# A change to a kernel

A Trainium2 kernel in raw Bass. Each change is traced through the code before it is run; then its result is given, and at the end why.

## The inputs

The reference program's inputs, by name, type and shape:

~~~text
x: float32 [32, 64, 256]
cond_64: float32 [32, 64]
mask_BxS_bf1: bool [32, 64]
L0_cond_g_norm: float32 [256]
L0_cond_Wq: float32 [256, 1024]
L0_cond_Wkv: float32 [256, 128]
L0_cond_q_scale: float32 [64]
L0_cond_k_scale: float32 [64]
L0_cond_null_attn_bias: float32 [16]
L0_cond_w0: float32 [1, 256]
L0_cond_b0: float32 [256]
L0_cond_g0: float32 [256]
L0_cond_w1: float32 [256, 256]
L0_cond_b1: float32 [256]
L0_cond_g1: float32 [256]
L0_cond_w2: float32 [256, 16]
L0_cond_b2: float32 [16]
L0_cond_Wout: float32 [1024, 256]
L0_cond_g_out: float32 [256]
L0_attn_Wq: float32 [256, 256]
L0_attn_Wk: float32 [256, 256]
L0_attn_Wv: float32 [256, 256]
L0_attn_Wo: float32 [256, 256]
L0_attn_decay_logit: float32 []
L0_attn_out_scale: float32 []
L0_cond2_wt: float32 [8, 256]
L0_cond2_wg: float32 [8, 64]
L0_cond2_w_gate: float32 [8, 256, 128]
L0_cond2_w_up: float32 [8, 256, 128]
L0_cond2_w_down: float32 [8, 128, 256]
L0_cond2_sw_gate: float32 [256, 256]
L0_cond2_sw_up: float32 [256, 256]
L0_cond2_sw_down: float32 [256, 256]
L0_ffn_W1: float32 [256, 1024]
L0_ffn_b1: float32 [1024]
L0_ffn_W2: float32 [1024, 256]
L0_ffn_b2: float32 [256]
~~~

## The kernel

This version passes the check below. Parts that the changes do not touch are left out, as marked.

~~~python
import concourse.bass as bass
from concourse import mybir
from contextlib import ExitStack
F32 = mybir.dt.float32
F32R = mybir.dt.float32r
U32 = mybir.dt.uint32
U8 = mybir.dt.uint8
ALU = mybir.AluOpType
ACT = mybir.ActivationFunctionType
AX_X = mybir.AxisListType.X
P = 128
B, S, D = 32, 64, 256
T = B * S
NT = T // P
KD = D // P
H, DH = 16, 64
HP = H // 2
NK = S + 1
QKV = H * DH + 2 * DH
NB3 = 3
QB = QKV // NB3
QH = QB // DH
PB = QH // 2
E, M = 8, 128
NS = 2
U = NS + E
INTER = 1024
FB = INTER // P
G = 4
GT = T // G
TG = GT // P
SB = GT // S
BIG = 1.5e38
EPS = 1e-5
BANK = 512
def adaln_attention_ffn(nc, a, out):
    ctx = ExitStack()
    with ctx:
        def sb(name, shape, dt=F32, scope=ctx):
            return scope.enter_context(nc.sbuf_tensor(name, shape, dt))
        xs = sb("xs", [P, NT, D])
        ident = sb("ident", [P, P])
# ... lines 43 to 60 left out
            def s1(name, shape, dt=F32):
                return sb(name, shape, dt, first)
# ... lines 63 to 113 left out
                def s2(name, shape, dt=F32):
                    return sb(name, shape, dt, early2)
# ... lines 116 to 171 left out
        bank = [ctx.enter_context(nc.psum_tensor(f"bank{i}", [P, BANK], F32)) for i in range(8)]
        rel_dram = nc.dram_tensor("rel_scratch", (H, S, S), F32, kind="Internal")
        sems = {}
        for n in """ld_x0 ld_x1 ld_qkv ld_out ld_att ld_mlp ld_cols ld_mask ld_null ld_late st_rel ld_bias ld_u ld_f st_out
# ... lines 176 to 185 left out
            sems[n] = ctx.enter_context(nc.semaphore("s_" + n))
        def wait(e, name, count):
            if not isinstance(count, int) or count > 0:
                e.wait_ge(sems[name], count)
        def settle(e):
            e.memset(carrier[:, :], 0.0)
        def dma_wait(e, name, n):
            e.wait_ge(sems[name], 16 * n)
        def done(ins, name):
            ins.then_inc(sems[name], 1)
        def load(e, dst, src, name):
            e.dma_start(dst, src).then_inc(sems[name], 16)
        def chain(e, own):
            counts = {}
            def link(ins, name=own):
                counts[name] = counts.get(name, 0) + 1
                done(ins, name)
                e.wait_ge(sems[name], counts[name])
            return link
        GN, GO, KSC, QSC, DLG, OSC, NKC, NSS, NRN, KQS, LNV, LNR, POS, GOS, NKK, NX, MXN, ABX, EXA, LNA, LND, EX1 = (
            0, 2, 4, 5, 6, 7, 8, 9, 10, 11, 12, 13, 14, 15, 17, 18, 19, 20, 21, 22, 23, 24)
        def col(c, n=P):
            return colsc[0:n, c:c + 1]
        FIRST_I, LAST_I = -2, NT + 2
        STEADY0, STEADY1 = 4, NT - 3
        PAIRS = (STEADY1 - STEADY0 + 1) // 2
        def pipeline(e, body, extra=None):
            def edge(i):
                body(i, i % 2, lambda off: 0 <= i + off < NT)
            for i in range(FIRST_I, STEADY0):
                edge(i)
            with e.Fori(0, PAIRS) as r:
                for half_step in range(2):
                    body(2 * r + (STEADY0 + half_step), (STEADY0 + half_step) % 2, lambda off: True)
                if extra is not None:
                    extra(r)
            for i in range(STEADY0 + 2 * PAIRS, LAST_I + 1):
                edge(i)
        def groups(e, body):
            body(0)
            with e.Fori(1, G) as g:
                body(g)
        def span(lo, n):
            return slice(lo, lo + n) if isinstance(lo, int) else bass.ds(lo, n)
        def at_tile(t3, i):
            if isinstance(i, int):
                return t3[:, i, :]
            return t3[:, bass.ds(i, 1), :].rearrange("p o d -> p (o d)")
        def split_passes(e, dst, stat, mov, start, stop, **kw):
            e.matmul(dst, stat[0], mov[0], start=start, stop=False, **kw)
            e.matmul(dst, stat[0], mov[1], start=False, stop=False, **kw)
            return e.matmul(dst, stat[1], mov[0], start=False, stop=stop, **kw)
        RV_EXP = 3
        RV_PER_GROUP = RV_EXP + 14
        def round_unit(e, g, u):
            n, par = U * g + u, u % 2
            wait(e, "hw", n + 1)
            if u >= 2:
                wait(e, "down_t", n - 1)
            wait(e, "f2_t", FB * g)
            done(e.activation(hh[:, par, :], hw[:, par, :], ACT.Copy), "hh")
        block = ctx.enter_context(nc.Block())
        @block.sync
        def _(e):
            x_v = a["x"].rearrange("(t two) s d -> (two s) t d", two=2)
            def kp(name):
                return a[name].rearrange("(k p) n -> p k n", p=P)
            def row(name, n):
                return a[name].rearrange("(o d) -> o d", o=1).to_broadcast([n, a[name].shape[0]])
# ... lines 255 to 293 left out
            def load_unit(gv, uv, dv, x):
                for n, v in enumerate((gv, uv)):
                    load(e, stage[:, n * D:(n + 1) * D].rearrange("p (k e m) -> p k e m", k=KD, e=1), v[:, :, x, :], "ld_u")
                load(e, stage[:, 2 * D:3 * D].rearrange("p (e n) -> p e n", e=1), dv[:, x, :], "ld_u")
# ... lines 298 to 300 left out
            with e.Fori(0, E) as x:
                wait(e, "unit", x + NS)
                load_unit(gate_e, up_e, down_e, bass.ds(x, 1))
            wait(e, "x1", NT)
            wait(e, "unit", U)
            for c in range(KD):
# ... lines 307 to 310 left out
            def group(g):
                wait(e, "obuf", 2 * g + 2)
                load(e, out_v[:, span(g * TG, TG), :], obuf[:, :, :], "st_out")
# ... lines 314 to 316 left out
        def _(e):
            link = chain(e, "pc")
            def diagonal(t, pattern, base, cm):
                return e.affine_select(out=t, in_=t, compare_op=ALU.not_equal, fill=1.0, base=base,
                                       pattern=pattern, channel_multiplier=cm)
# ... lines 322 to 338 left out
            with nc.allow_non_contiguous_dma(reason="small columns"):
                def column(c, src, lo=0, n=P):
                    load(e, colsc[lo:lo + n, c:c + 1], src, "ld_cols")
                def vec(name):
                    return a[name].rearrange("(p o) -> p o", o=1)
# ... lines 344 to 364 left out
            dma_wait(e, "ld_null", H + 2)
            link(e.tensor_copy(bias[:, :, S:NK], nullb[:, :].rearrange("p (h o) -> p h o", o=1)))
            wait(e, "a_decay", 1)
            link(e.affine_select(out=decay[:, :], in_=decay[:, :], compare_op=ALU.is_gt, fill=0.0, base=0,
                                 pattern=[[-1, P]], channel_multiplier=1))
            link(e.memset(decay[S:P, 0:S], 0.0), "p_dec")
            selr = biasm[0:2 * E, :, :].rearrange("p h k -> p (h k)")[:, 0:E * P].rearrange("p (e c) -> p e c", e=E)
            link(e.memset(selr, 0.0))
            link(diagonal(selr, [[-1, E], [0, P]], 0, 1))
# ... lines 374 to 376 left out
            for b in range(2):
                for r in range(2):
                    last = e.tensor_copy(kblk[r * DH:(r + 1) * DH, b, r * NK + S:r * NK + S + 1],
                                         colsc[r * DH:(r + 1) * DH, NKK:NKK + 1])
            link(last, "p_nkk")
            dma_wait(e, "ld_bias", 2)
# ... lines 383 to 387 left out
            def split_unit(u):
                e.wait_ge(sems["ld_u"], 48 * (u + 1))
                dst_h, dst_l = at_tile(wu_h, u), at_tile(wu_l, u)
                done(e.tensor_tensor(dst_h, stage[:, :], ones[:, :].to_broadcast([P, 3 * D]), ALU.mult), "unit_h")
                wait(e, "unit_h", u + 1)
                done(e.tensor_tensor(dst_l, stage[:, :], dst_h.bitcast(F32), ALU.subtract), "unit")
                wait(e, "unit", u + 1)
            for u in range(NS):
                split_unit(u)
            def body(i, par, live):
                if live(0):
                    wait(e, "kT", i + 1)
                    wait(e, "sim_t", NB3 * i)
                    wait(e, "rn", i + 1)
                    for b in range(2):
                        for r in range(2):
                            last = e.tensor_tensor(kblk[r * DH:(r + 1) * DH, b, r * NK:r * NK + S],
                                                   kT[r * DH:(r + 1) * DH, b * S:(b + 1) * S],
                                                   colsc[r * DH:(r + 1) * DH, KQS:KQS + 1].to_broadcast([DH, S]), ALU.mult)
                    done(last, "kblk")
                    wait(e, "kblk", i + 1)
                if live(-2):
                    wait(e, "ln2_ve", i - 1)
                    wait(e, "zn", i - 2)
                    done(e.tensor_tensor(rs2[:, :], ve2[:, :], half[:, 0:1], ALU.pow), "ln2_rs")
                if live(1):
                    wait(e, "sim", i + 1)
                    done(e.tensor_tensor(biasm[:, :, :], bias[:, :, :],
                                         (mneg[:, i + 1:i + 2, :] if isinstance(i, int) else mneg[:, bass.ds(i + 1, 1), :])
                                         .to_broadcast([P, H, NK]), ALU.add), "biasm")
                if live(2):
                    wait(e, "ln1_ve", i + 3)
                    wait(e, "xn", i + 2)
                    done(e.tensor_tensor(rs1[:, :], ve1[:, :], half[:, 0:1], ALU.pow), "ln1_rs")
                if live(1):
                    wait(e, "ss_c", i + 2)
                    wait(e, "qn", i + 1)
                    done(e.tensor_tensor(rn[:, :], sc[:, :], half[:, :], ALU.pow), "rn")
            pipeline(e, body, extra=lambda r: split_unit(r + NS))
            for u in range(NS + PAIRS, U):
                split_unit(u)
            wait(e, "x1", NT)
            def group(g):
                wait(e, "xg", g + 1)
                wait(e, "obuf", 2 * g)
                done(e.tensor_tensor(xb[:, :, :], xg[:, :, :], b2r[:, :].rearrange("p (o d) -> p o d", o=1)
                                     .to_broadcast([P, TG, D]), ALU.add), "xb")
                for u in range(U):
                    wait(e, "hh", U * g + u + 1)
                    done(e.tensor_tensor(hl[:, u % 2, :], hw[:, u % 2, :], hh[:, u % 2, :].bitcast(F32), ALU.subtract), "hl")
                for j in range(FB):
                    wait(e, "fh", FB * g + j + 1)
                    done(e.tensor_tensor(hl[:, j % 2, :], hw[:, j % 2, :], hh[:, j % 2, :].bitcast(F32), ALU.subtract), "fl")
            groups(e, group)
        @block.scalar
        def _(e):
# ... lines 444 to 450 left out
            for n in range(2):
                wait(e, "v_hn", n + 1)
                link(e.activation(h1[:, :], h0[:, :], ACT.Silu), "a_sil")
                if n == 0:
                    for k in range(KD):
                        wait(e, "v_rawqkv", k + 1)
                        link(e.activation(wqkv_h[:, k, :], raw_qkv[:, k, :], ACT.Copy), "a_qkvh")
                    dma_wait(e, "ld_out", 1)
                    link(e.activation(wout_h[:, :, :], raw_out[:, :, :], ACT.Copy), "a_wouth")
            wait(e, "v_wvof", 1)
            link(e.activation(wvo_h[:, :, :], wvo_f[:, :, :], ACT.Copy), "a_wvoh")
            wait(e, "t_nvw", 1)
            link(e.activation(nvw[:, :], bank[6][0:H, 0:D], ACT.Copy), "a_nvw")
            dma_wait(e, "ld_late", KD + 4)
            link(e.activation(wt_h[:, :, :], wt_raw[:, :, :], ACT.Copy), "a_wth")
            def body(i, par, live):
                if live(0):
                    wait(e, "sim_t", NB3 * i)
                    for c in range(2):
                        wait(e, "qT_t", 2 * i + c + 1)
                        done(e.activation(qT[:, 4 * c:4 * c + 4, :], bank[4 + c][:, :].rearrange("p (b t) -> p b t", b=4), ACT.Copy), "qT")
                if live(1):
                    wait(e, "xnT", i + 2)
                    wait(e, "qkv", NB3 * (i + 1))
                    done(e.activation(xnT_h[:, :, :], bank[0][:, 0:D].rearrange("p (k t) -> p k t", k=KD), ACT.Copy), "xnT_h")
                if live(-3):
                    wait(e, "rt_t", i - 2)
                    wait(e, "vo_t", i - 3)
                    done(e.activation(rT_h[:, :, :], bank[7][:, 0:D].rearrange("p (k t) -> p k t", k=KD), ACT.Copy), "rT_h")
                if live(-1):
                    wait(e, "av_t", 2 * (i - 1))
                    for c in range(2):
                        wait(e, "pT_t", 2 * (i - 1) + c + 1)
                        done(e.activation(pT_h[:, 4 * c:4 * c + 4, :], bank[4 + c][:, :].rearrange("p (b t) -> p b t", b=4), ACT.Copy), "pT_h")
                    wait(e, "pnT_t", i)
                    wait(e, "wo_t", i - 1)
                    done(e.activation(pnT[:, :], bank[0][0:H, 0:P], ACT.Copy), "pnT")
                if live(-2):
                    wait(e, "znT_t", i - 1)
                    wait(e, "sc_t", i - 2)
                    done(e.activation(znT[:, :, :], bank[0][:, 0:D].rearrange("p (k t) -> p k t", k=KD), ACT.Copy), "znT")
                if live(0):
                    wait(e, "simc", i + 1)
                    wait(e, "pr", i)
                    done(e.activation(pe[:, :, :], sim[:, :, :], ACT.Exp), "pe")
                if live(1):
                    wait(e, "ss", i + 1)
                    for c in range(NB3):
                        wait(e, "qkv", NB3 * (i + 1) + c + 1)
                        n = min(QH, H + 1 - QH * c)
                        done(e.activation(sq[:, QH * c:QH * c + n, :], bank[1 + c][:, 0:n * DH].rearrange("p (h d) -> p h d", d=DH),
                                          ACT.Square), "sq")
                if live(-1):
                    wait(e, "wo_t", i - 1)
                    for b in range(2):
                        wait(e, "av_t", 2 * (i - 1) + b + 1)
                        done(e.activation(oT_h[:, :, b * S:(b + 1) * S], bank[6 + b][:, :].rearrange("p (c t) -> p c t", c=HP), ACT.Copy), "oT_h")
                if live(1):
                    wait(e, "av_t", 2 * i)
                    wait(e, "qkv", NB3 * (i + 2))
                    for b, r in ((0, 0), (0, 1), (1, 0), (1, 1)):
                        last = e.activation(vblk_h[r * DH:(r + 1) * DH, 1 - par, b, r * DH:(r + 1) * DH],
                                            bank[NB3][b * S:(b + 1) * S, QB - DH:QB], ACT.Copy)
                    done(last, "v_h")
                if live(-2):
                    wait(e, "uT_t", i - 1)
                    done(e.activation(uT[:, :, :], bank[5][:, 0:D].rearrange("p (k t) -> p k t", k=KD), ACT.Copy), "uT")
            pipeline(e, body)
            dma_wait(e, "ld_f", 4)
            for c in range(4):
                dst = w1_h[:, c, :] if c < KD else w2_h[:, (c - KD) * 4:(c - KD) * 4 + 4, :].rearrange("p k n -> p (k n)")
                done(e.activation(dst, fstage[:, c, :], ACT.Copy), "f_h")
            def group(g):
                wait(e, "up_t", U * g)
                for k in range(KD):
                    wait(e, "x1T_t", KD * g + k + 1)
                    done(e.activation(x1T_h[:, k, :], bank[k][:, :], ACT.Copy), "x1T_h")
                for u in range(U):
                    n = U * g + u
                    if u == NS:
# ... lines 531 to 533 left out
                        wait(e, "wb_t", E * g)
                        done(e.activation(wT[:, :], bank[3][0:2 * E, :], ACT.Copy), "wT")
                    wait(e, "gate_t", n + 1)
                    wait(e, "lk", n)
                    done(e.activation(gs[:, :], bank[4 + u % 2][:, :], ACT.Copy), "gs")
                    if u > 0:
                        round_unit(e, g, u - 1)
                round_unit(e, g, U - 1)
                wait(e, "f1_t", FB * g)
                for k in range(KD):
                    wait(e, "down_t", U * g + U)
                    done(e.activation(yT_h[:, k, :], bank[k][:, :], ACT.Copy), "yT_h")
                for j in range(FB):
                    wait(e, "fr", FB * g + j + 1)
# ... lines 548 to 553 left out
        def _(e):
            link = chain(e, "vc")
            def subtract(dst, full, upper, name):
                done(e.tensor_tensor(dst, full, upper.bitcast(F32), ALU.subtract), name)
            dma_wait(e, "ld_cols", 2 * KD + 8)
# ... lines 559 to 612 left out
            wait(e, "a_wvoh", 1)
            link(e.tensor_tensor(wvo_l[:, :, :], wvo_f[:, :, :], wvo_h[:, :, :].bitcast(F32), ALU.subtract), "v_wvo")
            wait(e, "a_wth", 1)
            link(e.tensor_tensor(wt_l[:, :, :], wt_raw[:, :, :], wt_h[:, :, :].bitcast(F32), ALU.subtract), "v_wtl")
            def layer_norm_stats(src, n, t, st, m, ve_ready, ve, rs_taken):
                done(e.bn_stats(st6[:, n, :], src), st)
                wait(e, st, t + 1)
                settle(e)
                done(e.bn_aggr(mv[:, n, :], st6[:, n, :]), m)
                wait(e, m, t + 1)
                wait(e, rs_taken, t)
                done(e.tensor_scalar(ve[:, :], mv[:, n, 1:2], EPS, None, ALU.add), ve_ready)
            def body(i, par, live):
                if live(0):
                    wait(e, "kT_t", i + 1)
                    wait(e, "kblk", i)
                    done(e.tensor_copy(kT[:, :], bank[0][:, 0:P]), "kT")
                if live(-2):
                    wait(e, "wo_t", i - 1)
                    layer_norm_stats(bank[6][:, 0:D], 1, i - 2, "st2", "mv2", "ln2_ve", ve2, "ln2_rs")
                if live(1):
                    wait(e, "xnT_h", i + 2)
                    subtract(xnT_l[:, :, :], bank[0][:, 0:D].rearrange("p (k t) -> p k t", k=KD), xnT_h[:, :, :], "xnT_l")
                if live(-3):
                    wait(e, "sc_t", i - 2)
                    wait(e, "rt_t", i - 3)
                    done(e.scalar_tensor_tensor(at[:, :], bank[7][:, 0:P], D ** -0.5, decay[:, :], ALU.mult, ALU.mult), "at")
                if live(-2):
                    wait(e, "ln2_rs", i - 1)
                    wait(e, "rt_t", i - 3)
                    done(e.tensor_scalar(zn[:, par, :], bank[6][:, 0:D], mv[:, 1, 0:1], rs2[:, 0:1], ALU.subtract, ALU.mult), "zn")
                if live(0):
                    wait(e, "biasm", i + 1)
                    wait(e, "pe", i)
                    for c in range(NB3):
                        n = min(QH, H - QH * c)
                        wait(e, "sim_t", NB3 * i + c + 1)
                        last = e.tensor_tensor(sim[:, QH * c:QH * c + n, :], bank[1 + c][:, 0:n * NK].rearrange("p (h k) -> p h k", k=NK),
                                               biasm[:, QH * c:QH * c + n, :], ALU.add)
                    done(last, "sim")
                    wait(e, "sim", i + 1)
                    done(e.reduce_max(mx[:, :], sim[:, :, :], AX_X), "mx")
                if live(-3):
                    wait(e, "rT_h", i - 2)
                    subtract(rT_l[:, :, :], bank[7][:, 0:D].rearrange("p (k t) -> p k t", k=KD), rT_h[:, :, :], "rT_l")
                if live(0):
                    wait(e, "mx", i + 1)
                    done(e.tensor_tensor(sim[:, :, :], sim[:, :, :], mx[:, :].rearrange("p (h o) -> p h o", o=1).to_broadcast([P, H, NK]),
                                         ALU.subtract), "simc")
                if live(-1):
                    for c in range(2):
                        wait(e, "pT_h", 2 * (i - 1) + c + 1)
                        subtract(pT_l[:, 4 * c:4 * c + 4, :], bank[4 + c][:, :].rearrange("p (b t) -> p b t", b=4),
                                 pT_h[:, 4 * c:4 * c + 4, :], "pT_l")
                if live(0):
                    wait(e, "pe", i + 1)
                    done(e.reduce_sum(den[:, :], pe[:, :, :], AX_X), "den")
                    wait(e, "den", i + 1)
                    done(e.reciprocal(rden[:, :], den[:, :]), "rden")
                    wait(e, "rden", i + 1)
                    wait(e, "pnT_t", i)
                    for lo, n, dst in ((0, S, pr[:, 0:H * S]), (S, 1, pr[:, H * S:H * NK])):
                        last = e.tensor_tensor(dst.rearrange("p (h k) -> p h k", h=H), pe[:, :, lo:lo + n],
                                               rden[:, :].rearrange("p (h o) -> p h o", o=1).to_broadcast([P, H, n]), ALU.mult)
                    done(last, "pr")
                if live(1):
                    wait(e, "sq", NB3 * (i + 2))
                    done(e.reduce_sum(ss[:, :], sq[:, :, :], AX_X), "ss")
                    wait(e, "ss", i + 2)
                    wait(e, "rn", i + 1)
                    done(e.tensor_scalar(sc[:, :], ss[:, :], 1e-24, None, ALU.max), "ss_c")
                if live(2):
                    if isinstance(i, int) and i + 2 < 4:
                        dma_wait(e, "ld_x0", 1)
                    elif isinstance(i, int):
                        dma_wait(e, "ld_x1", 1)
                    wait(e, "xn", i + 2)
                    layer_norm_stats(at_tile(xs, i + 2), 0, i + 2, "st1", "mv1", "ln1_ve", ve1, "ln1_rs")
                if live(-1):
                    for b in range(2):
                        wait(e, "oT_h", 2 * (i - 1) + b + 1)
                        subtract(oT_l[:, :, b * S:(b + 1) * S], bank[6 + b][:, :].rearrange("p (c t) -> p c t", c=HP),
                                 oT_h[:, :, b * S:(b + 1) * S], "oT_l")
                if live(1):
                    wait(e, "rn", i + 2)
                    wait(e, "kT_t", i + 1)
                    wait(e, "v_h", i + 2)
                    done(e.tensor_scalar(kn2[:, :, :], bank[NB3][:, QB - 2 * DH:QB - DH].rearrange("p (o d) -> p o d", o=1).to_broadcast([P, 2, DH]),
                                         rn[:, H:H + 1], None, ALU.mult), "kn2")
                    wait(e, "qT_t", 2 * (i + 1))
                    for c in range(NB3):
                        n = min(QH, H - QH * c)
                        last = e.tensor_tensor(qn[:, QH * c:QH * c + n, :], bank[1 + c][:, 0:n * DH].rearrange("p (h d) -> p h d", d=DH),
                                               rn[:, QH * c:QH * c + n].rearrange("p (h o) -> p h o", o=1).to_broadcast([P, n, DH]), ALU.mult)
                    done(last, "qn")
                    wait(e, "v_h", i + 2)
                    for b, r in ((0, 0), (0, 1), (1, 0), (1, 1)):
                        at_b = (slice(r * DH, (r + 1) * DH), 1 - par, b, slice(r * DH, (r + 1) * DH))
                        last = e.tensor_tensor(vblk_l[at_b], bank[NB3][b * S:(b + 1) * S, QB - DH:QB], vblk_h[at_b].bitcast(F32), ALU.subtract)
                    done(last, "vblk")
                if live(-3):
                    wait(e, "vo_t", i - 2)
                    done(e.tensor_tensor(at_tile(xs, i - 3), bank[4][:, 0:D], at_tile(xs, i - 3), ALU.add), "x1")
                if live(2):
                    wait(e, "ln1_rs", i + 3)
                    wait(e, "xnT", i + 2)
                    done(e.tensor_scalar(xn[:, :], at_tile(xs, i + 2), mv[:, 0, 0:1], rs1[:, 0:1], ALU.subtract, ALU.mult), "xn")
            pipeline(e, body)
            wait(e, "x1", NT)
            for c in range(4):
                wait(e, "f_h", c + 1)
                pick = (lambda w1, w2: w1[:, c, :] if c < KD else w2[:, (c - KD) * 4:(c - KD) * 4 + 4, :].rearrange("p k n -> p (k n)"))
                subtract(pick(w1_l, w2_l), fstage[:, c, :], pick(w1_h, w2_h), "f_l")
            def group(g):
                wait(e, "x1T_t", KD * g)
                wait(e, "xb", g)
                done(e.tensor_copy(xg[:, :, :], xs[:, span(g * TG, TG), :]), "xg")
                for k in range(KD):
                    wait(e, "x1T_h", KD * g + k + 1)
                    subtract(x1T_l[:, k, :], bank[k][:, :], x1T_h[:, k, :], "x1T_l")
                wait(e, "lg_t", g + 1)
                done(e.tensor_scalar(lgT[:, :], bank[2][0:E, :], 0.5, None, ALU.mult), "lgT")
                def unit(u):
                    n = U * g + u
                    par = u % 2
                    wait(e, "gs", n + 1)
                    wait(e, "hw", n)
                    done(e.scalar_tensor_tensor(lk[:, :], gs[:, :], 0.01, gs[:, :], ALU.mult, ALU.max), "lk")
                    wait(e, "lk", n + 1)
                    wait(e, "up_t", n + 1)
                    if u >= 2:
                        wait(e, "hl", n - 1)
                    else:
                        wait(e, "hl", n)
                        wait(e, "fl", FB * g)
                    if u < NS:
                        done(e.tensor_tensor(hw[:, par, :], lk[:, :], bank[6 + par][:, :], ALU.mult), "hw")
                    else:
                        done(e.tensor_tensor(hu[:, :], lk[:, :], bank[6 + par][:, :], ALU.mult), "hu")
                        wait(e, "hu", E * g + u - NS + 1)
                        wait(e, "wb_t", E * g + u - NS + 1)
# ... lines 754 to 757 left out
                def rlink(ins):
                    step[0] += 1
                    done(ins, "rv")
                    wait(e, "rv", RV_PER_GROUP * g + step[0])
                def over_experts(t):
                    return t[:, :].rearrange("p (t o) -> p t o", o=1).to_broadcast([P, TG, E])
# ... lines 764 to 815 left out
        def _(e):
            wait(e, "p_const", 1)
            dma_wait(e, "ld_mlp", 8)
            for n in range(2):
                wait(e, "a_sil", n + 1)
                for k in range(KD):
                    last = e.transpose(bank[0][:, k * DH:(k + 1) * DH], h1[:, k * P:(k + 1) * P], ident[0:DH, 0:DH])
                done(last, "t_hT")
                wait(e, "v_hT", n + 1)
# ... lines 825 to 827 left out
            wait(e, "v_lin", 2)
            done(e.transpose(bank[0][0:H, 0:DH], relp[:, :], ident[0:DH, 0:DH]), "t_rel")
            dma_wait(e, "ld_att", 5)
            for k in range(KD):
                for j in range(KD):
                    last = e.transpose(bank[5][:, k * D + j * P:k * D + (j + 1) * P], raw_att[:, 3, j, k * P:(k + 1) * P], ident[:, :])
            done(last, "t_woT")
            for i in range(KD):
# ... lines 836 to 844 left out
            dma_wait(e, "ld_out", 1)
            for c in range(HP):
                last = e.matmul(bank[6][0:H, 0:D], nvsel[:, c, :], raw_out[:, c, :], start=c == 0, stop=c == HP - 1)
            done(last, "t_nvw")
            wait(e, "v_wvof", 1)
            wait(e, "v_mqk", KD)
            wait(e, "a_nvw", 1)
            wait(e, "v_rel", 1)
            def body(i, par, live):
                if live(0):
                    wait(e, "kn2", i + 1)
                    wait(e, "znT", i - 2)
                    done(e.transpose(bank[0][:, 0:P], kn2[:, :, :].rearrange("p a d -> p (a d)"), ident[:, :]), "kT_t")
                    wait(e, "qn", i + 1)
                    wait(e, "x1", i - 3)
                    wait(e, "uT", i - 2)
                    for c in range(2):
                        for j in range(4):
                            h = 8 * c + 2 * j
                            last = e.transpose(bank[4 + c][:, j * P:(j + 1) * P], qn[:, h:h + 2, :].rearrange("p h d -> p (h d)"), ident[:, :])
                        done(last, "qT_t")
                if live(-2):
                    wait(e, "oT_l", 2 * (i - 1))
                    wait(e, "pnT", i - 1)
                    for c in range(HP):
                        split_passes(e, bank[6][:, 0:D], (oT_h[:, c, :], oT_l[:, c, :]), (wout_h[:, c, :], wout_l[:, c, :]), c == 0, False)
                    done(e.matmul(bank[6][:, 0:D], pnT[:, :], nvw[:, :], start=False, stop=True), "wo_t")
                if live(1):
                    wait(e, "xn", i + 2)
                    wait(e, "kT", i + 1)
                    for k in range(KD):
                        last = e.transpose(bank[0][:, k * P:(k + 1) * P], xn[:, k * P:(k + 1) * P], ident[:, :])
                    done(last, "xnT")
                if live(-3):
                    wait(e, "uT", i - 2)
                    wait(e, "oT_l", 2 * (i - 1) if live(-2) else 2 * NT)
                    for k in range(KD):
                        last = e.matmul(bank[7][:, 0:P], znT[:, k, :], uT[:, k, :], start=k == 0, stop=k == KD - 1)
                    done(last, "sc_t")
                if live(0):
                    wait(e, "kblk", i + 1)
                    wait(e, "qT", 2 * (i + 1))
                    wait(e, "vblk", i + 1)
                    for c in range(HP):
                        for b in range(2):
                            last = e.matmul(bank[1 + c // PB][b * S:(b + 1) * S, (c % PB) * 2 * NK:(c % PB + 1) * 2 * NK],
                                            qT[:, c, b * S:(b + 1) * S], kblk[:, b, :], start=True, stop=True)
                        if c % PB == PB - 1 or c == HP - 1:
                            done(last, "sim_t")
                if live(-3):
                    wait(e, "at", i - 2)
                    for k in range(KD):
                        last = e.matmul(bank[7][:, k * P:(k + 1) * P], zn[:, 1 - par, k * P:(k + 1) * P], at[:, :], start=True, stop=True)
                    done(last, "rt_t")
                if live(-1):
                    wait(e, "pr", i)
                    wait(e, "qT", 2 * (i + 1) if live(0) else 2 * NT)
                    wait(e, "xnT_l", i + 2 if live(1) else NT)
                    for c in range(2):
                        for j in range(4):
                            h = 8 * c + 2 * j
                            last = e.transpose(bank[4 + c][:, j * P:(j + 1) * P], pr[:, h * S:(h + 2) * S], ident[:, :])
                        done(last, "pT_t")
                    done(e.transpose(bank[0][0:H, 0:P], pr[:, H * S:H * NK], ident[:, :]), "pnT_t")
                if live(1):
                    wait(e, "xnT_l", i + 2)
                    wait(e, "sim", i + 1)
                    for c in range(NB3):
                        for k in range(KD):
                            last = split_passes(e, bank[1 + c][:, 0:QB], (xnT_h[:, k, :], xnT_l[:, k, :]),
                                                (wqkv_h[:, k, c * QB:(c + 1) * QB], wqkv_l[:, k, c * QB:(c + 1) * QB]), k == 0, k == KD - 1)
                        done(last, "qkv")
                if live(-2):
                    wait(e, "zn", i - 1)
                    wait(e, "pnT", i if live(-1) else NT)
                    wait(e, "xnT_l", i + 2 if live(1) else NT)
                    for k in range(KD):
                        last = e.transpose(bank[0][:, k * P:(k + 1) * P], zn[:, par, k * P:(k + 1) * P], ident[:, :])
                    done(last, "znT_t")
                if live(-1):
                    wait(e, "pT_l", 2 * i)
                    wait(e, "vblk", i)
                    wait(e, "zn", i - 1)
                    wait(e, "rT_l", i - 2)
                    for b in range(2):
                        last = split_passes(e, bank[6 + b][:, :], (vblk_h[:, 1 - par, b, :], vblk_l[:, 1 - par, b, :]),
                                            (pT_h[:, :, b * S:(b + 1) * S], pT_l[:, :, b * S:(b + 1) * S]), True, True)
                        done(last, "av_t")
                if live(-3):
                    wait(e, "rT_l", i - 2)
                    wait(e, "pT_l", 2 * i if live(-1) else 2 * NT)
                    for k in range(KD):
                        last = split_passes(e, bank[4][:, 0:D], (rT_h[:, k, :], rT_l[:, k, :]), (wvo_h[:, k, :], wvo_l[:, k, :]), k == 0, k == KD - 1)
                    done(last, "vo_t")
                if live(-2):
                    wait(e, "znT", i - 1)
                    wait(e, "pT_l", 2 * i if live(-1) else 2 * NT)
                    for j in range(KD):
                        for k in range(KD):
                            last = e.matmul(bank[5][:, j * P:(j + 1) * P], mqk[:, k, j * P:(j + 1) * P], znT[:, k, :], start=k == 0, stop=k == KD - 1)
                    done(last, "uT_t")
            wait(e, "v_wvo", 1)
# ... lines 947 to 952 left out
            wait(e, "v_wtl", 1)
            wait(e, "x1", NT)
            def group(g):
                wait(e, "xg", g + 1)
                wait(e, "yT_l", KD * g)
                for k in range(KD):
                    for t in range(TG):
                        last = e.transpose(bank[k][:, t * P:(t + 1) * P], xg[:, t, k * P:(k + 1) * P], ident[:, :])
                    done(last, "x1T_t")
                wait(e, "x1T_l", KD * (g + 1))
                x_parts = [(x1T_h[:, k, :], x1T_l[:, k, :]) for k in range(KD)]
                wait(e, "hw", U * g)
                for k in range(KD):
                    split_passes(e, bank[2][:, :], (wt_h[:, k, :], wt_l[:, k, :]), x_parts[k], k == 0, False)
                done(e.matmul(bank[2][:, :], wgT[:, :], condT[:, span(g * SB, SB)].rearrange("c (s o) -> c s o", o=1).to_broadcast([DH, SB, S]),
                              start=False, stop=True), "lg_t")
                def gate_up(u):
                    n = U * g + u
# ... lines 971 to 985 left out
                def down(u):
                    wait(e, "hl", U * g + u + 1)
                    for k in range(KD):
                        w = slice(2 * D + k * P, 2 * D + (k + 1) * P)
                        last = split_passes(e, bank[k][:, :], (wu_h[:, u, w], wu_l[:, u, w]), (hh[:, u % 2, :], hl[:, u % 2, :]), u == 0, u == U - 1)
                    done(last, "down_t")
                def spread(u):
                    wait(e, "hw", U * g + u)
                    done(e.matmul(bank[2][:, :], sel[:, u - NS, :], wT[:, :], start=True, stop=True), "wb_t")
# ... lines 995 to 1015 left out
                def second(j):
                    wait(e, "fl", FB * g + j + 1)
                    for t in range(TG):
                        last = split_passes(e, bank[6 + t // 2][:, (t % 2) * D:(t % 2 + 1) * D],
                                            (hh[:, j % 2, t * P:(t + 1) * P], hl[:, j % 2, t * P:(t + 1) * P]),
                                            (w2_h[:, j, :], w2_l[:, j, :]), j == 0 and t % 2 == 0, j == FB - 1, skip_group_check=True)
                    done(last, "f2_t")
# ... lines 1023 to 1033 left out
_SHORT = {
# ... lines 1035 to 1045 left out
def kernel(**inputs):
# ... lines 1047 to 1051 left out
    for short, name in _SHORT.items():
# ... lines 1053 to 1058 left out
        aps[short] = nc.dram_tensor("in_" + short, v.shape, mybir.dt.from_np(v.dtype), kind="ExternalInput").ap()
    out = nc.dram_tensor("out", (B, S, D), F32, kind="ExternalOutput").ap()
# ... lines 1061 to 1064 left out
~~~

## The check

Each version is built for the chip and then run in the instruction-level simulator with its race detector on. The run must end, and the outputs must be finite and agree with the reference within bounds. A version can fail by a data race, a semaphore race, a deadlock, NaN or inf, wrong values, a read of memory that it has not written, or a refusal by the build. The simulator fills memory that was never written with NaN and refuses most reads of bytes that still belong to an earlier tile.

## Change 1, to the kernel above

~~~diff
--- before.py
+++ after.py
@@ -399,11 +399,11 @@
                     wait(e, "kT", i + 1)
                     wait(e, "sim_t", NB3 * i)
                     wait(e, "rn", i + 1)
-                    for b in range(2):
-                        for r in range(2):
-                            last = e.tensor_tensor(kblk[r * DH:(r + 1) * DH, b, r * NK:r * NK + S],
-                                                   kT[r * DH:(r + 1) * DH, b * S:(b + 1) * S],
-                                                   colsc[r * DH:(r + 1) * DH, KQS:KQS + 1].to_broadcast([DH, S]), ALU.mult)
+                    wait(e, "pr", i)
+                    for r in range(2):
+                        head = slice(r * DH, (r + 1) * DH)
+                        last = e.tensor_tensor(kblk[head, :, r * NK:r * NK + S], kT[head, :].rearrange("p (b s) -> p b s", b=2),
+                                               colsc[head, KQS:KQS + 1].rearrange("p (o s) -> p o s", o=1).to_broadcast([DH, 2, S]), ALU.mult)
                     done(last, "kblk")
                     wait(e, "kblk", i + 1)
                 if live(-2):
@@ -411,18 +411,25 @@
                     wait(e, "zn", i - 2)
                     done(e.tensor_tensor(rs2[:, :], ve2[:, :], half[:, 0:1], ALU.pow), "ln2_rs")
                 if live(1):
-                    wait(e, "sim", i + 1)
+                    wait(e, "sim", NB3 * (i + 1))
                     done(e.tensor_tensor(biasm[:, :, :], bias[:, :, :],
                                          (mneg[:, i + 1:i + 2, :] if isinstance(i, int) else mneg[:, bass.ds(i + 1, 1), :])
                                          .to_broadcast([P, H, NK]), ALU.add), "biasm")
+                if live(1):
+                    wait(e, "ss_c", i + 2)
+                    wait(e, "qn", i + 1)
+                    done(e.tensor_tensor(rn[:, :], sc[:, :], half[:, :], ALU.pow), "rn")
                 if live(2):
                     wait(e, "ln1_ve", i + 3)
                     wait(e, "xn", i + 2)
                     done(e.tensor_tensor(rs1[:, :], ve1[:, :], half[:, 0:1], ALU.pow), "ln1_rs")
-                if live(1):
-                    wait(e, "ss_c", i + 2)
-                    wait(e, "qn", i + 1)
-                    done(e.tensor_tensor(rn[:, :], sc[:, :], half[:, :], ALU.pow), "rn")
+                if live(0):
+                    wait(e, "rden", i + 1)
+                    wait(e, "pnT_t", i)
+                    for lo, n, dst in ((0, S, pr[:, 0:H * S]), (S, 1, pr[:, H * S:H * NK])):
+                        last = e.tensor_tensor(dst.rearrange("p (h k) -> p h k", h=H), pe[:, :, lo:lo + n],
+                                               rden[:, :].rearrange("p (h o) -> p h o", o=1).to_broadcast([P, H, n]), ALU.mult)
+                    done(last, "pr")
             pipeline(e, body, extra=lambda r: split_unit(r + NS))
             for u in range(NS + PAIRS, U):
                 split_unit(u)
@@ -485,26 +492,31 @@
                     wait(e, "pnT_t", i)
                     wait(e, "wo_t", i - 1)
                     done(e.activation(pnT[:, :], bank[0][0:H, 0:P], ACT.Copy), "pnT")
-                if live(-2):
-                    wait(e, "znT_t", i - 1)
-                    wait(e, "sc_t", i - 2)
-                    done(e.activation(znT[:, :, :], bank[0][:, 0:D].rearrange("p (k t) -> p k t", k=KD), ACT.Copy), "znT")
+                def squares(c):
+                    if c == 0:
+                        wait(e, "ss", i + 1)
+                    wait(e, "qkv", NB3 * (i + 1) + c + 1)
+                    n = min(QH, H + 1 - QH * c)
+                    done(e.activation(sq[:, QH * c:QH * c + n, :], bank[1 + c][:, 0:n * DH].rearrange("p (h d) -> p h d", d=DH),
+                                      ACT.Square), "sq")
+                if live(1):
+                    for c in range(NB3 - 1):
+                        squares(c)
                 if live(0):
                     wait(e, "simc", i + 1)
                     wait(e, "pr", i)
                     done(e.activation(pe[:, :, :], sim[:, :, :], ACT.Exp), "pe")
                 if live(1):
-                    wait(e, "ss", i + 1)
-                    for c in range(NB3):
-                        wait(e, "qkv", NB3 * (i + 1) + c + 1)
-                        n = min(QH, H + 1 - QH * c)
-                        done(e.activation(sq[:, QH * c:QH * c + n, :], bank[1 + c][:, 0:n * DH].rearrange("p (h d) -> p h d", d=DH),
-                                          ACT.Square), "sq")
+                    squares(NB3 - 1)
                 if live(-1):
                     wait(e, "wo_t", i - 1)
                     for b in range(2):
                         wait(e, "av_t", 2 * (i - 1) + b + 1)
                         done(e.activation(oT_h[:, :, b * S:(b + 1) * S], bank[6 + b][:, :].rearrange("p (c t) -> p c t", c=HP), ACT.Copy), "oT_h")
+                if live(-2):
+                    wait(e, "znT_t", i - 1)
+                    wait(e, "sc_t", i - 2)
+                    done(e.activation(znT[:, :, :], bank[0][:, 0:D].rearrange("p (k t) -> p k t", k=KD), ACT.Copy), "znT")
                 if live(1):
                     wait(e, "av_t", 2 * i)
                     wait(e, "qkv", NB3 * (i + 2))
@@ -647,10 +659,9 @@
                     for c in range(NB3):
                         n = min(QH, H - QH * c)
                         wait(e, "sim_t", NB3 * i + c + 1)
-                        last = e.tensor_tensor(sim[:, QH * c:QH * c + n, :], bank[1 + c][:, 0:n * NK].rearrange("p (h k) -> p h k", k=NK),
-                                               biasm[:, QH * c:QH * c + n, :], ALU.add)
-                    done(last, "sim")
-                    wait(e, "sim", i + 1)
+                        done(e.tensor_tensor(sim[:, QH * c:QH * c + n, :], bank[1 + c][:, 0:n * NK].rearrange("p (h k) -> p h k", k=NK),
+                                               biasm[:, QH * c:QH * c + n, :], ALU.add), "sim")
+                    wait(e, "sim", NB3 * (i + 1))
                     done(e.reduce_max(mx[:, :], sim[:, :, :], AX_X), "mx")
                 if live(-3):
                     wait(e, "rT_h", i - 2)
@@ -664,23 +675,26 @@
                         wait(e, "pT_h", 2 * (i - 1) + c + 1)
                         subtract(pT_l[:, 4 * c:4 * c + 4, :], bank[4 + c][:, :].rearrange("p (b t) -> p b t", b=4),
                                  pT_h[:, 4 * c:4 * c + 4, :], "pT_l")
-                if live(0):
-                    wait(e, "pe", i + 1)
-                    done(e.reduce_sum(den[:, :], pe[:, :, :], AX_X), "den")
-                    wait(e, "den", i + 1)
-                    done(e.reciprocal(rden[:, :], den[:, :]), "rden")
-                    wait(e, "rden", i + 1)
-                    wait(e, "pnT_t", i)
-                    for lo, n, dst in ((0, S, pr[:, 0:H * S]), (S, 1, pr[:, H * S:H * NK])):
-                        last = e.tensor_tensor(dst.rearrange("p (h k) -> p h k", h=H), pe[:, :, lo:lo + n],
-                                               rden[:, :].rearrange("p (h o) -> p h o", o=1).to_broadcast([P, H, n]), ALU.mult)
-                    done(last, "pr")
                 if live(1):
                     wait(e, "sq", NB3 * (i + 2))
                     done(e.reduce_sum(ss[:, :], sq[:, :, :], AX_X), "ss")
                     wait(e, "ss", i + 2)
                     wait(e, "rn", i + 1)
                     done(e.tensor_scalar(sc[:, :], ss[:, :], 1e-24, None, ALU.max), "ss_c")
+                if live(-1):
+                    for b in range(2):
+                        wait(e, "oT_h", 2 * (i - 1) + b + 1)
+                        subtract(oT_l[:, :, b * S:(b + 1) * S], bank[6 + b][:, :].rearrange("p (c t) -> p c t", c=HP),
+                                 oT_h[:, :, b * S:(b + 1) * S], "oT_l")
+                if live(0):
+                    wait(e, "pe", i + 1)
+                    done(e.reduce_sum(den[:, :], pe[:, :, :], AX_X), "den")
+                    wait(e, "den", i + 1)
+                    wait(e, "pr", i)
+                    done(e.reciprocal(rden[:, :], den[:, :]), "rden")
+                if live(-3):
+                    wait(e, "vo_t", i - 2)
+                    done(e.tensor_tensor(at_tile(xs, i - 3), bank[4][:, 0:D], at_tile(xs, i - 3), ALU.add), "x1")
                 if live(2):
                     if isinstance(i, int) and i + 2 < 4:
                         dma_wait(e, "ld_x0", 1)
@@ -688,11 +702,6 @@
                         dma_wait(e, "ld_x1", 1)
                     wait(e, "xn", i + 2)
                     layer_norm_stats(at_tile(xs, i + 2), 0, i + 2, "st1", "mv1", "ln1_ve", ve1, "ln1_rs")
-                if live(-1):
-                    for b in range(2):
-                        wait(e, "oT_h", 2 * (i - 1) + b + 1)
-                        subtract(oT_l[:, :, b * S:(b + 1) * S], bank[6 + b][:, :].rearrange("p (c t) -> p c t", c=HP),
-                                 oT_h[:, :, b * S:(b + 1) * S], "oT_l")
                 if live(1):
                     wait(e, "rn", i + 2)
                     wait(e, "kT_t", i + 1)
@@ -710,9 +719,6 @@
                         at_b = (slice(r * DH, (r + 1) * DH), 1 - par, b, slice(r * DH, (r + 1) * DH))
                         last = e.tensor_tensor(vblk_l[at_b], bank[NB3][b * S:(b + 1) * S, QB - DH:QB], vblk_h[at_b].bitcast(F32), ALU.subtract)
                     done(last, "vblk")
-                if live(-3):
-                    wait(e, "vo_t", i - 2)
-                    done(e.tensor_tensor(at_tile(xs, i - 3), bank[4][:, 0:D], at_tile(xs, i - 3), ALU.add), "x1")
                 if live(2):
                     wait(e, "ln1_rs", i + 3)
                     wait(e, "xnT", i + 2)
@@ -851,6 +857,12 @@
             wait(e, "a_nvw", 1)
             wait(e, "v_rel", 1)
             def body(i, par, live):
+                if live(-2):
+                    wait(e, "oT_l", 2 * (i - 1))
+                    wait(e, "pnT", i - 1)
+                    for c in range(HP):
+                        split_passes(e, bank[6][:, 0:D], (oT_h[:, c, :], oT_l[:, c, :]), (wout_h[:, c, :], wout_l[:, c, :]), c == 0, False)
+                    done(e.matmul(bank[6][:, 0:D], pnT[:, :], nvw[:, :], start=False, stop=True), "wo_t")
                 if live(0):
                     wait(e, "kn2", i + 1)
                     wait(e, "znT", i - 2)
@@ -863,12 +875,6 @@
                             h = 8 * c + 2 * j
                             last = e.transpose(bank[4 + c][:, j * P:(j + 1) * P], qn[:, h:h + 2, :].rearrange("p h d -> p (h d)"), ident[:, :])
                         done(last, "qT_t")
-                if live(-2):
-                    wait(e, "oT_l", 2 * (i - 1))
-                    wait(e, "pnT", i - 1)
-                    for c in range(HP):
-                        split_passes(e, bank[6][:, 0:D], (oT_h[:, c, :], oT_l[:, c, :]), (wout_h[:, c, :], wout_l[:, c, :]), c == 0, False)
-                    done(e.matmul(bank[6][:, 0:D], pnT[:, :], nvw[:, :], start=False, stop=True), "wo_t")
                 if live(1):
                     wait(e, "xn", i + 2)
                     wait(e, "kT", i + 1)
@@ -908,19 +914,12 @@
                     done(e.transpose(bank[0][0:H, 0:P], pr[:, H * S:H * NK], ident[:, :]), "pnT_t")
                 if live(1):
                     wait(e, "xnT_l", i + 2)
-                    wait(e, "sim", i + 1)
                     for c in range(NB3):
+                        wait(e, "sim", NB3 * i + c + 1)
                         for k in range(KD):
                             last = split_passes(e, bank[1 + c][:, 0:QB], (xnT_h[:, k, :], xnT_l[:, k, :]),
                                                 (wqkv_h[:, k, c * QB:(c + 1) * QB], wqkv_l[:, k, c * QB:(c + 1) * QB]), k == 0, k == KD - 1)
                         done(last, "qkv")
-                if live(-2):
-                    wait(e, "zn", i - 1)
-                    wait(e, "pnT", i if live(-1) else NT)
-                    wait(e, "xnT_l", i + 2 if live(1) else NT)
-                    for k in range(KD):
-                        last = e.transpose(bank[0][:, k * P:(k + 1) * P], zn[:, par, k * P:(k + 1) * P], ident[:, :])
-                    done(last, "znT_t")
                 if live(-1):
                     wait(e, "pT_l", 2 * i)
                     wait(e, "vblk", i)
@@ -930,6 +929,13 @@
                         last = split_passes(e, bank[6 + b][:, :], (vblk_h[:, 1 - par, b, :], vblk_l[:, 1 - par, b, :]),
                                             (pT_h[:, :, b * S:(b + 1) * S], pT_l[:, :, b * S:(b + 1) * S]), True, True)
                         done(last, "av_t")
+                if live(-2):
+                    wait(e, "zn", i - 1)
+                    wait(e, "pnT", i if live(-1) else NT)
+                    wait(e, "xnT_l", i + 2 if live(1) else NT)
+                    for k in range(KD):
+                        last = e.transpose(bank[0][:, k * P:(k + 1) * P], zn[:, par, k * P:(k + 1) * P], ident[:, :])
+                    done(last, "znT_t")
                 if live(-3):
                     wait(e, "rT_l", i - 2)
                     wait(e, "pT_l", 2 * i if live(-1) else 2 * NT)
~~~

### Trace

1. Hunks in order.
 - Pool `kblk`: four instructions become two, spanning both `b`; adds `wait(e, "pr", i)`.
 - Pool `biasm`: waits on `sim` at `NB3 * (i + 1)`. `rn` goes ahead of `ln1_rs`. `pr` arrives from Vector as Pool's last live piece.
 - Scalar: `squares(0)` and `squares(1)` before `pe`, `squares(2)` after; `znT` moves behind `oT_h`.
 - Vector: `sim` is incremented per chunk; the `pr` block leaves; `oT_l`, `den`/`rden` and `x1` are reordered; `rden` gains a wait on `pr`.
 - Tensor: `wo_t` becomes first; `znT_t` moves behind `av_t`; the `qkv` wait becomes per chunk.

2. Operands of the new `kblk`. `kblk[head, :, r*NK:r*NK+S]` is [64,2,64]. `kT[head, :]` is [64,128], viewed as [64,2,64], so b=1 reads columns 64..127 as before. The `colsc` column becomes [64,1,1] broadcast to [64,2,64]. All start at partition 0 or 64, in SBUF, and partitions come from dim 0 only. The same elements get written, S-wide, leaving the null column S untouched. The overwrite is still held by `wait(e, "sim_t", NB3 * i)`.

3. Operands of `pr` on Pool. `pe`, `rden` and `pr` are SBUF tensors, so the Trainium skill's GPSIMD rule against PSUM is not touched. Both inputs and the output start at partition 0, and each partition uses its own data, so no Q7 core reads another core's partitions. Only the second instruction increments; the two are on a queue that the skill describes as FIFO per core, and completion needs all eight cores, so the second's completion covers the first.

4. Who protects `pe`, `rden` and `den` now? Pool waits `rden` i+1, and Vector issues the reciprocal after `wait(e, "den", i + 1)`, so `rden` i+1 implies the reduction over `pe` finished too. Scalar overwrites `pe` for tile i after `pr` i, meaning Pool's product for tile i-1 is complete, and that product waited for `rden` i. Both readers are covered. `rden` is rewritten after Vector's `wait(e, "pr", i)`.

5. `den` lost Vector's wait on `rden`. Can the reduction of tile 1 overwrite `den` while the reciprocal of tile 0 reads it? It waits `pe` 2; Scalar's `pe` for tile 1 waited `pr` 1; Pool's `pr` for tile 0 waited `rden` 1. The chain closes it for each tile.

6. `pr` overwritten on Pool: `wait(e, "pnT_t", i)`. Tile 5 waits 5, the count after tile 4's null transpose, which TensorE issues after the eight pT transposes of tile 4. TensorE's matmuls complete in program order, so all reads are done.

7. `sim` counts. Each tile adds 3. Users printed: Vector before the max, 3(i+1); Pool before `biasm` for tile i+1, 3(i+1), meaning all chunks of tile i have read the old `biasm`; TensorE before `qkv` chunk c, 3i+c+1. At i=-1 the latter gives -2, -1, 0, which `wait` skips; at i=0 it gives 1, 2, 3; at i=7, 22, 23, 24. Chunk c reads bank 1+c, and with QH=6 and PB=3 that holds heads 6c on. So `qkv` into bank 1 may run while Vector reads bank 2: different banks, no collision. No printed waiter keeps the old scale.

8. Do the early squares meet another engine in their bank? `squares(0)` reads bank 1 after `qkv` 3(i+1)+1, which came after `sim` had left bank 1. Vector's later reads of that bank for `qn` follow `rn` i+2, which follows `ss_c`, `ss` and all of `sq`. The `sq` buffer is guarded by `ss` i+1 at c=0; later chunks follow on the same queue. The bank 3 read of `squares(2)` precedes `v_h` on Scalar, and `kn2` waits `v_h`.

9. Bank 6 with `wo_t` first. At i it overwrites tile i-2's av result; `wait(e, "oT_l", 2 * (i - 1))` says both halves have been subtracted, and `oT_l` waited `oT_h`, so Scalar has read them as well. Then av writes bank 6 again after `zn` i-1. `pnT` i-1 is tile i-2's. Scalar's overwrites of `oT_h` and `pnT` wait `wo_t` i-1. These hold.

10. Bank 0 with `znT_t` later. Writers in order: kT, xnT, pnT, znT. `znT_t` waits `pnT` i and `xnT_l`. The next kT waits `znT` i-2 in its own iteration, i.e. the previous body's `znT`. In the drain at i=NT no kT exists: does pnT overwrite bank 0 before `znT` was read? TensorE's earlier `uT_t` waited `znT` i-1 in iteration NT-1, so it cannot. At i=NT-1 xnT is absent; pnT follows the sim matmuls, which waited `kblk` and so `kT`. The `znT` buffer is overwritten after `sc_t` i-2 (old uses by `uT_t` also precede that on the queue), unchanged.

11. Bank 4 and `x1`. `x1` for tile i-3 is earlier but keeps `vo_t` i-2, and qT still waits `x1` i-3. It touches `xs` tile i-3, while the statistics behind it read tile i+2.

12. A cycle, for a middle trip i=6. TensorE starts on `oT_l` 10, `pnT` 5, `kn2` 7, `xn` 8: all from bodies before 6. Pool's `kblk` waits `kT` 7, `rn` 7 and `pr` 6, its own last product. That product waits `rden` 6 and `pnT_t` 5, both in body 5. Vector goes through `kT`, statistics, `zn` (Pool's `ln2_rs`, needing only `ln2_ve`), `sim` with `biasm` 7 from body 5, `mx`, `simc`, pT_l. TensorE's `qkv` needs `sim` 19..21 and `xnT_l`; no square is needed. Scalar: pT_h, pnT, squares 0 and 1, then `pe`, with `simc` 7 already reachable, then square 2. Vector's `ss` follows.

13. Continuing. `oT_l` needs `av_t`, whose waits (`pT_l` 12, `vblk` 6, `zn` 5, `rT_l` 4) lie earlier. `rden` needs `pr` 6. `x1` needs `vo_t` 4, behind `znT_t`, which needs only `pnT` 6, `zn` 5 and `xnT_l` 8. Scalar's `znT` follows it. Pool takes `biasm`, `rn` (`ss_c` 8, `qn` 7), then `ln1_rs` (`ln1_ve` 9), matching Vector's order, then `pr` (`rden` 7, `pnT_t` 6). `kn2` waits `rn` 8, free by then; the final `xn` waits `ln1_rs` 9. No cycle.

14. Ends. i=-2 runs only the live(2) pieces; i=-1 adds live(1), with `rn` wait `qn` 0 skipped. At i=NT Pool has no `pr`, and TensorE uses `pr` NT from body NT-1. `split_unit` after `pr` waits only on loads and itself. Sync's lines between are partly left out, but the printed load waits on `unit`, not on the pipeline.

15. Semaphore writers: `pr` is now incremented by Pool alone, `sim` by Vector alone, `sq` by Scalar alone, each in queue order; no second producer remains.

16. Weighing. No race, cycle or stale read emerged. The riskiest new access is Pool's read of `pe` and `rden`; it is closed by Scalar's `wait(e, "pr", i)`, Vector's new `wait(e, "pr", i)` and Pool's `wait(e, "rden", i + 1)`. Arithmetic is the same, so values should hold. The forecast is that the version passes.

Verdict before the run: it passes the check (chance of passing: 88 in 100).

### Result

The version passed the check.

## Why change 1 passed

A near version failed with a data race:

~~~text
RaceCondition: Serialization hazard (Pool instruction with Q7 core 4 reading SBUF partitions 64-79 then Pool instruction with Q7 core 0 reading SBUF partitions 64-79): the earlier instruction is Pool instruction #85 and engine Pool is only synchronized with Pool instructions through #83 when the current instruction issues; two Q7 cores both reading, or both writing, the same 16 SBUF partitions at the same time can corrupt data and hang the Pool engine (seen on trn2 hardware). Make the Pool engine wait for the earlier instruction's completion before it issues the current one.
Earlier instruction:
[cut]
~~~

From that version to this one:

~~~diff
--- before.py
+++ after.py
@@ -400,9 +400,9 @@
                     wait(e, "sim_t", NB3 * i)
                     wait(e, "rn", i + 1)
-                    for b in range(2):
-                        for r in range(2):
-                            last = e.tensor_tensor(kblk[r * DH:(r + 1) * DH, b, r * NK:r * NK + S],
-                                                   kT[r * DH:(r + 1) * DH, b * S:(b + 1) * S],
-                                                   colsc[r * DH:(r + 1) * DH, KQS:KQS + 1].to_broadcast([DH, S]), ALU.mult)
+                    wait(e, "pr", i)
+                    for r in range(2):
+                        head = slice(r * DH, (r + 1) * DH)
+                        last = e.tensor_tensor(kblk[head, :, r * NK:r * NK + S], kT[head, :].rearrange("p (b s) -> p b s", b=2),
+                                               colsc[head, KQS:KQS + 1].rearrange("p (o s) -> p o s", o=1).to_broadcast([DH, 2, S]), ALU.mult)
                     done(last, "kblk")
                     wait(e, "kblk", i + 1)
~~~

The risk lies at the seam between two Pool bodies. `pr` is now Pool's last product, two instructions over 128 partitions from start 0, so Q7 core 4 reads partitions 64-79. The next body's `kblk` for `r` = 1 starts at partition 64; cores are counted from the operand's start, so core 0 reads 64-79.

`wait(e, "pr", i)` before `kblk` holds it back until the previous product has completed on every core. The near version lacks that line. Its message names core 4 then core 0 on partitions 64-79, with #85 outstanding and Pool synchronized only through #83: likely the second `pr` instruction against the `r` = 1 `kblk`, as the pair is cut.

That two cores may not read the same partitions unordered comes from the message; the GPSIMD page of the Trainium skill supports its basis, that consecutive Pool instructions are no barrier between cores. Before the change, `rn` ended Pool's body and `wait(e, "rn", i + 1)` covered it. At i = 0, `pr` 0 is skipped, but `kT` 1 follows Vector's `xn`, which waited `ln1_rs` 2. Merging over `b` keeps the same starts, so by the code it does not supply the order; that merge alone was not run.

On a chip. No chip run of this version is shown, and a pass in the simulator leaves that open.

The trace in hindsight. The verdict rested on steps 4 to 13, whose data and cycle checks stand, but the riskiest seam was missed. Step 3, "so no Q7 core reads another core's partitions", holds only inside `pr`: against the `r` = 1 `kblk`, core 0 reads 64-79, which core 4 reads in `pr`. Step 12, "needing only `ln2_ve`": `ln2_rs` at i = 6 also waits `zn` 4, from body 5, and queues behind `kblk`. Step 16 ranks Pool's reads of `pe` and `rden` riskiest and omits `wait(e, "pr", i)` before `kblk`. Step 14 touched partly left-out Sync lines. The pass settles the doubts on cycles and values in the simulator.

To carry over. When work moves to the end of a Pool body, compare its start partition with those of the Pool instructions that follow it, the second as well as the first (here `r` = 0 starts at 0 like `pr`, and only `r` = 1 differs), and check that the wait between them covers the new last instruction (here by naming its semaphore, `pr`), not only the one that used to be last.
